# A change to a kernel

A Trainium2 kernel in raw Bass. Each change is traced through the code before it is run; then its result is given, and at the end why.

## The inputs

From the reference program:

~~~python
kernel_name = 'mk_adj_ffn_d1_adj_512_6ccd2b'
~~~

The reference program's inputs, by name, type and shape:

~~~text
x: float32 [3327, 512]
adj: float32 [3327, 3327]
L0_gnn_w: float32 [512, 512]
L0_ffn_gw1: float32 [512, 256]
L0_ffn_gb1: float32 [256]
L0_ffn_gw2: float32 [256, 8]
L0_ffn_gb2: float32 [8]
L0_ffn_we1: float32 [8, 512, 1024]
L0_ffn_be1: float32 [8, 1024]
L0_ffn_we2: float32 [8, 1024, 512]
L0_ffn_be2: float32 [8, 512]
~~~

## The kernel

This version passes the check below. Parts that the changes do not touch are left out, as marked.

~~~python
import concourse.bass as bass
from concourse import mybir
from contextlib import ExitStack
F32 = mybir.dt.float32
F32R = mybir.dt.float32r
BF16 = mybir.dt.bfloat16
I32 = mybir.dt.int32
U32 = mybir.dt.uint32
ALU = mybir.AluOpType
ACT = mybir.ActivationFunctionType
AX = mybir.AxisListType
P = 128
N_TOK = 3327
NT = -(-N_TOK // P)
NP = NT * P
D = 512
DC = D // P
GH = 256
GC = GH // P
E = 8
H = 1024
HC = H // P
TOP_K = 2
EPS = 1e-5
S_ROWS = 256
SJ = S_ROWS // P
CAP = -(-NP // S_ROWS) * S_ROWS
STEPS = (TOP_K * NP + E * (S_ROWS - 1)) // S_ROWS
DUMMY = NP
ROWS = NP + S_ROWS
SLOTS = (E + 1) * CAP
CW = 512
CT = CW // P
NCH = -(-NP // CW)
RING = 4
def build(nc, x, adj, adj_t, w, gw1, gb1, gw2, gb2, we1, be1, we2, be2, out):
    ctx = ExitStack()
    with ctx:
        arena = [-(-nc.sbuf_base // 32) * 32]
        def at(name, shape, dt):
            n = 1
            for k in shape[1:]:
                n *= k
            size = -(-n * (2 if dt == BF16 else 4) // 32) * 32
            t = nc.alloc_sbuf_tensor_at(name, shape, dt, offset=arena[0])
            arena[0] += size
            return t
        def sem(name):
            return ctx.enter_context(nc.semaphore(name))
        ident = at("ident", [P, P], F32)
# ... lines 51 to 106 left out
        pay = at("pay", [P, 2, 2, TOP_K, 2], I32)
# ... lines 108 to 117 left out
        HALF = NP // 2
# ... lines 119 to 123 left out
        def over(name, shape, dt, place):
            return nc.alloc_sbuf_tensor_at(name, shape, dt, offset=place)
# ... lines 126 to 137 left out
        PRE = SLOTS // P
# ... lines 139 to 157 left out
        bank = [ctx.enter_context(nc.psum_tensor(f"bank{b}", [P, 512], F32)) for b in range(8)]
        BY, BG, BS = 4, 6, 7
        L_AT, R_AT, C_AT = 0, 32, 64
        m_dram = nc.dram_tensor("m_dram", (P, CT, D), F32).ap()
        xln = nc.dram_tensor("xln", (ROWS, D), F32).ap()
        lists = nc.dram_tensor("lists", (SLOTS, 2), I32).ap()
# ... lines 164 to 180 left out
        bank_full = sem("bank_full")
        bank_read = sem("bank_read")
        late_st = sem("late_st")
        late_ld = sem("late_ld")
        m_full = sem("m_full")
        w_hi_done = sem("w_hi_done")
        w_lo_done = sem("w_lo_done")
        mt_ready = sem("mt_ready")
        mt_hi_done = sem("mt_hi_done")
        mt_lo_done = sem("mt_lo_done")
        y_ready = sem("y_ready")
        neg_done = sem("neg_done")
        exp_done = sem("exp_done")
        x1_done = sem("x1_done")
        mv2_done = sem("mv2_done")
        rstd2_done = sem("rstd2_done")
# ... lines 197 to 200 left out
        xt_hi_done = sem("xt_hi_done")
        xt_lo_done = sem("xt_lo_done")
        g_ready = sem("g_ready")
        g_done = sem("g_done")
        l_ready = sem("l_ready")
        lc_done = sem("lc_done")
        le_done = sem("le_done")
        pd_done = sem("pd_done")
        pe2_done = sem("pe2_done")
        mask_done = sem("mask_done")
        r_ready = sem("r_ready")
        route_done = sem("route_done")
        list_st = sem("list_st")
        sched_done = sem("sched_done")
        dve_own = sem("dve_own")
        pool_own = sem("pool_own")
        phase1 = sem("phase1")
        lg_ld = sem("lg_ld")
        ly_ld = sem("ly_ld")
        w1_ld = [sem(f"w1_ld{i}") for i in range(4)]
        w2_ld = [sem(f"w2_ld{i}") for i in range(4)]
        be1_ld = sem("be1_ld")
        be2_ld = sem("be2_ld")
        xg_ld = sem("xg_ld")
        xe_ready = sem("xe_ready")
# ... lines 226 to 241 left out
        LATE = 3
        M_AT = {0: 0, 1: 1, 2: 2, LATE: 1, 4: 0, 5: 2, 6: 0}
        turns = [((2, 3), 0, 3), ((0, 1), 0, 6), ((2, 3), 3, 9), ((0, 1), 6, 12), ((2, 3), 9, 15),
                 ((0, 1), 12, 18), ((2, 3), 15, 21), ((0, 1), 18, NT), ((2, 3), 21, NT)]
        units = []
        for cs, j0, j1 in turns:
            units += [(0, j, c, j == j0, j == j1 - 1) for j in range(j0, j1) for c in cs]
        for g in range(1, NCH - 3):
            units += [(g, j, g + 3, j == 0, j == NT - 1) for j in range(NT)]
        NU = len(units)
        N_PAIR = NT // 2
        FIRST = next(u for u, v in enumerate(units) if v[0] == 1)
        def chunk_tiles(c):
            return min(CT, NT - c * CT)
        def bank_no(g, c, i):
            return (c % 2 * CT if g == 0 else 0) + i
        full = [(u, v[2], i) for u, v in enumerate(units) if v[4] for i in range(chunk_tiles(v[2]))]
        number = {(u, i): n + 1 for n, (u, c, i) in enumerate(full)}
        def before_bank(u, b):
            ns = [n + 1 for n, (v, c, i) in enumerate(full) if v < u and bank_no(units[v][0], c, i) == b]
            return ns[-1] if ns else 0
        last_turn = {c: u for u, c, i in full}
        first_turn = {}
        for u, c, i in full:
            first_turn.setdefault(c, u)
        need = {}
        for u, v in enumerate(units):
            need.setdefault(v[1], u)
        row_at = {}
        for j in range(NT):
            row_at.setdefault(max(0, min(4 * (j - 2), need[j] - 2)), []).append(j)
        pair_at, spread = {}, {}
        for p in range(N_PAIR):
            ready = last_turn[2 * p // CT] + 2
            before = pair_at[p - 1] + 5 * spread[p - 1] if p else 0
            pair_at[p] = max(ready, before, FIRST + 1)
            spread[p] = 2 if units[min(pair_at[p], NU - 1)][2] == NCH - 1 else 1
        pair_at[N_PAIR - 1] = NU + 3
        STAGE = {"mt": 0, "y0": 1, "elu0": 2, "y1": 3, "xt0": 4, "elu1": 4, "norm1": 5, "xt1": 6, "gate": 7,
                 "logit": 8, "rank": 9}
        def stage_at(p, name):
            return pair_at[p] + STAGE[name] * spread[p]
        REACT = RING
        def events(stages, shift):
            found = {}
            for p in range(N_PAIR):
                for name, fn in stages:
                    found.setdefault(stage_at(p, name) + shift, []).append((fn, p))
            return found
        def run(found, u):
            for fn, p in found.pop(u, ()):
                fn(p)
        def finish(found):
            for u in sorted(found):
                run(found, u)
        def dinv(t):
            return rs[:, t, 1:2]
        def wait_unit(eng, u):
            if units[u][4]:
                eng.wait_ge(bank_full, number[u, chunk_tiles(units[u][2]) - 1])
            else:
                eng.wait_ge(unit_done, sum(1 for v in units[:u + 1] if not v[4]))
        def m_tile(t):
            return m_raw[:, M_AT[t // CT], t % CT, :]
        block = ctx.enter_context(nc.Block())
        @block.sync
        def _(sp):
            def load_rows(j):
                if j >= 2:
                    sp.wait_ge(xn_done, j - 1)
                sp.dma_start(x_in[:, j % 2, :], x[j * P:(j + 1) * P, :]).then_inc(x_ld[j % 2], 16)
                for h in range(2):
                    n = 2 * j + h
                    if n >= 3:
                        sp.wait_ge(deg_done, n - 2)
                    sp.dma_start(row_in[:, n % 3, :], adj[j * P:(j + 1) * P, h * HALF:(h + 1) * HALF])\
                      .then_inc(row_ld[n % 3], 16)
            def load_weights():
                sp.wait_ge(deg_done, 2 * NT)
                sp.dma_start(w_raw[:, :, :], w.rearrange("(c p) n -> p c n", p=P)).then_inc(w_ld, 16)
                sp.dma_start(gw1_raw[:, :, :], gw1.rearrange("(c p) n -> p c n", p=P)).then_inc(w_ld, 16)
            def load_pair_x(p):
                for q in range(2):
                    if p == 0:
                        sp.wait_ge(xn_done, NT - 1 + q)
                    else:
                        sp.wait_ge(x1_st[q], 16 * p)
                        sp.wait_ge(xl_done, 2 * p - 1 + q)
                    t = 2 * p + q
                    sp.dma_start(x_in[:, q, :], x[t * P:(t + 1) * P, :]).then_inc(x_ld[q], 16)
            def load_late():
                sp.wait_ge(late_st, 16)
                sp.wait_ge(x1_done, 2 * CT)
                sp.dma_start(m_raw[:, M_AT[LATE], :, :], m_dram).then_inc(late_ld, 16)
            post = events([("y0", load_pair_x)], 4)
            post.setdefault(stage_at(3, "rank") + 1, []).append((lambda p: load_late(), None))
            post.setdefault(need[NT - 1] + 8, []).append((lambda p: load_weights(), None))
            for u, (g, j, c, first, last) in enumerate(units):
                run(post, u)
                if u == 0:
                    load_rows(0)
                for jj in row_at.get(u, ()):
                    if jj + 1 < NT:
                        load_rows(jj + 1)
                if u >= RING:
                    sp.wait_ge(a_lo_done, u - RING + 1)
                n = chunk_tiles(c) * P
                sp.dma_start(a_raw[:, u % RING, 0:n],
                             adj_t[j * P:(j + 1) * P, c * CW:c * CW + n]).then_inc(a_ld[u % RING], 16)
                if u == 3:
                    sp.dma_start(gw2_sb[:, :, :], gw2.rearrange("(c p) n -> p c n", p=P)).then_inc(const_ld, 16)
                    sp.dma_start(gb1_sb[:, :], gb1).then_inc(const_ld, 16)
                    sp.dma_start(gb2_sb[:, :], gb2.partition_broadcast(P)).then_inc(const_ld, 16)
            finish(post)
            sp.wait_ge(phase1, 2)
            def step_loads(s, first):
# ... lines 358 to 383 left out
        def _(pool):
            own = [0]
            def link(ins):
                own[0] += 1
                ins.then_inc(pool_own, 1)
                pool.wait_ge(pool_own, own[0])
            pool.memset(ident[:, :], 0.0).then_inc(pool_own, 1)
            pool.memset(ones[:, :], 1.0).then_inc(pool_own, 1)
            pool.memset(ones_bf[:, :], 1.0).then_inc(pool_own, 1)
# ... lines 393 to 415 left out
            def norm_scale(j):
                k = j % 2
                pool.wait_ge(mv_done, j + 1)
                pool.wait_ge(deg_done, 2 * j + 2)
                link(pool.tensor_tensor(pk[:, k, 0:1], mv[:, j, 1:2], ln_add[:, 0:1], ALU.add))
                link(pool.tensor_tensor(deg1[:, k, :], deg[:, j, 0:1], deg[:, j, 1:2], ALU.add))
                link(pool.tensor_tensor(pk[:, k, 1:2], deg1[:, k, :], ln_add[:, 1:2], ALU.add))
                link(pool.tensor_tensor(rs[:, j, :], pk[:, k, :], ln_pow[:, :], ALU.pow))
                pool.tensor_tensor(scl[:, j:j + 1], rs[:, j, 0:1], rs[:, j, 1:2], ALU.mult).then_inc(scl_done, 1)
            def add_self(c):
                for i in range(chunk_tiles(c)):
                    t = c * CT + i
                    m = m_late[:, i, :] if c == LATE else m_tile(t)
                    pool.wait_ge(bank_read, number[last_turn[c], i])
                    if first_turn[c] != last_turn[c]:
                        link(pool.tensor_tensor(m, m, xs_hi[:, t, :].bitcast(F32), ALU.add))
                    pool.tensor_tensor(m, m, xs_lo[:, t, :].bitcast(F32), ALU.add).then_inc(m_full, 1)
                if c == LATE:
                    pool.wait_ge(m_full, (LATE + 1) * CT)
                    pool.dma_start(m_dram, m_late[:, :, :]).then_inc(late_st, 16)
            def norm2(p, q):
                for t in (2 * p + q,):
                    pool.wait_ge(mv2_done, t + 1)
                    link(pool.tensor_tensor(pk2[:, q, :], mv2[:, q, 1:2], ln_add[:, 0:1], ALU.add))
                    pool.tensor_tensor(rstd2[:, q, :], pk2[:, q, :], ln_pow[:, 0:1], ALU.pow).then_inc(rstd2_done, 1)
                    pool.dma_start(out[t * P:(t + 1) * P, :], x_in[:, q, :]).then_inc(x1_st[q], 16)
            def store_rows(p, q):
                for t in (2 * p + q,):
                    pool.wait_ge(xl_done, t + 1)
                    pool.dma_start(xln[t * P:(t + 1) * P, :], x_n[:, q, :]).then_inc(xln_st[q], 16)
            def scatter_lists(p):
                pool.wait_ge(route_done, p + 1)
                if p == 0:
                    pool.wait_ge(pre_st, 48)
                for q in range(2):
                    for k in range(TOP_K):
                        pool.indirect_dma_start(
                            out=lists[:, :], out_offset=bass.IndirectOffsetOnAxis(
                                ap=slot[:, p % 2, q, k:k + 1].bitcast(U32), axis=0),
                            in_=pay[:, p % 2, q, k, :], in_offset=None).then_inc(list_st, 16)
            for j in range(NT):
                norm_scale(j)
            work = []
            for c in range(NCH):
                work.append((last_turn[c] + REACT, 0, add_self, (c,)))
            for p in range(N_PAIR):
                work.append((stage_at(p, "elu0") + REACT, 1, norm2, (p, 0)))
                work.append((stage_at(p, "y1") + REACT, 2, store_rows, (p, 0)))
                work.append((stage_at(p, "elu1") + REACT, 1, norm2, (p, 1)))
                work.append((stage_at(p, "norm1") + REACT, 2, store_rows, (p, 1)))
                work.append((stage_at(p, "rank") + REACT, 3, scatter_lists, (p,)))
            for _, _, fn, args in sorted(work, key=lambda v: v[:2]):
                fn(*args)
            pool.wait_ge(list_st, 16 * 2 * TOP_K * N_PAIR)
            for q in range(2):
                pool.wait_ge(x1_st[q], 16 * N_PAIR)
                pool.wait_ge(xln_st[q], 16 * N_PAIR)
            pool.nop().then_inc(phase1, 1)
            pool.wait_ge(phase1, 2)
            def load_for_y(s):
                row = pool.value_load(sched[0:1, s, 0:1], min_val=0, max_val=SLOTS - S_ROWS)
                ex = pool.value_load(sched[0:1, s, 1:2], min_val=0, max_val=E - 1)
                pool.dma_start(list_y[:, :, :], lists[bass.ds(row, S_ROWS), :]
                               .rearrange("(p j) c -> p j c", p=P)).then_inc(ly_ld, 16)
                pool.dma_start(be2_sb[:, :], be2[bass.ds(ex, 1), :]
                               .rearrange("o n -> (o n)").partition_broadcast(P)).then_inc(be2_ld, 16)
            def gather(s, first):
                pool.wait_ge(lg_ld, 16 * s + 16)
                if not first:
                    pool.wait_ge(xe_ready, SJ * s)
                pool.sem_inc(waited, 1)
                for jj in range(SJ):
                    pool.indirect_dma_start(
                        out=x_g[:, jj, :], out_offset=None, in_=xln[:, :],
                        in_offset=bass.IndirectOffsetOnAxis(
                            ap=list_g[:, jj, 0:1].bitcast(U32), axis=0)).then_inc(xg_ld, 16)
            def add_rows(s):
                for jj in range(SJ):
                    pool.wait_ge(yw_done, SJ * s + jj + 1)
                    pool.sem_inc(waited, 1)
                    pool.indirect_dma_start(
                        out=out[:, :], out_offset=bass.IndirectOffsetOnAxis(
                            ap=list_y[:, jj, 0:1].bitcast(U32), axis=0),
                        in_=y_sb[:, jj, :], in_offset=None, compute_op=ALU.add).then_inc(y_add, 16)
                    pool.wait_ge(y_add, 16 * (SJ * s + jj + 1))
            gather(0, True)
# ... lines 502 to 511 left out
        def _(act):
            def evac_mt(p, q):
                t = 2 * p + q
                act.wait_ge(mt_ready, t + 1)
                if t > 0:
                    act.wait_ge(y_ready, t)
                act.activation(mt_hi[:, :, :], bank[BY + q][:, :].rearrange("p (c n) -> p c n", c=DC),
                               ACT.Copy).then_inc(mt_hi_done, 1)
            def exp_neg(p, q):
                t = 2 * p + q
                act.wait_ge(neg_done, t + 1)
                act.activation(m_tile(t), m_tile(t), ACT.Exp).then_inc(exp_done, 1)
            def evac_xt(p, q):
                if p == 0 and q == 0:
                    act.wait_ge(late_st, 16)
                act.wait_ge(xt_ready, 2 * p + q + 1)
                act.activation(xt_hi[:, :, q * P:(q + 1) * P],
                               bank[BG][:, :].rearrange("p (c n) -> p c n", c=DC),
                               ACT.Copy).then_inc(xt_hi_done, 1)
            def relu_gate(p):
                act.wait_ge(g_ready, p + 1)
                act.wait_ge(const_ld, 48)
                for hb in range(GC):
                    act.activation(g_t[:, hb, :], bank[BG][:, hb * 256:(hb + 1) * 256], ACT.Relu,
                                   bias=gb1_sb[:, hb:hb + 1]).then_inc(g_done, 1)
            def exp_logits(p):
                act.wait_ge(lc_done, p + 1)
                act.activation(le[:, :, :], lc[:, :, :], ACT.Exp).then_inc(le_done, 1)
                act.wait_ge(pd_done, p + 1)
                act.activation(pe2[:, :], pd[:, :], ACT.Exp).then_inc(pe2_done, 1)
            post = events([("mt", lambda p: evac_mt(p, 0)), ("y0", lambda p: evac_mt(p, 1)),
                           ("y0", lambda p: exp_neg(p, 0)), ("y1", lambda p: exp_neg(p, 1)),
                           ("xt0", lambda p: evac_xt(p, 0)), ("xt1", lambda p: evac_xt(p, 1)),
                           ("gate", relu_gate), ("logit", exp_logits)], REACT)
            def split_weights(_):
                act.wait_ge(w_ld, 32)
                act.activation(w_hi[:, :, :], w_raw[:, :, :], ACT.Copy).then_inc(w_hi_done, 1)
                act.activation(gw1_hi[:, :, :], gw1_raw[:, :, :], ACT.Copy).then_inc(w_hi_done, 1)
            post.setdefault(FIRST - 4, []).append((split_weights, None))
            def degree(j):
                for n in (2 * j, 2 * j + 1):
                    act.wait_ge(row_ld[n % 3], 16 * (n // 3 + 1))
                    act.activation(row_in[:, n % 3, :], row_in[:, n % 3, :], ACT.Copy,
                                   accum_out=deg[:, j, n % 2:n % 2 + 1]).then_inc(deg_done, 1)
            def xs_split(j):
                act.wait_ge(xn_done, j + 1)
                act.activation(xs_hi[:, j, :], x_n[:, j % 2, :], ACT.Copy).then_inc(xs_hi_done, 1)
            degree(0)
            for u, (g, j, c, first, last) in enumerate(units):
                run(post, u)
                for jj in row_at.get(u, ()):
                    xs_split(jj)
                    if jj + 1 < NT:
                        degree(jj + 1)
                n = chunk_tiles(c) * P
                act.wait_ge(a_ld[u % RING], 16 * (u // RING + 1))
                if u >= RING:
                    wait_unit(act, u - RING)
                act.activation(a_hi[:, u % RING, 0:n], a_raw[:, u % RING, 0:n], ACT.Copy).then_inc(a_hi_done, 1)
            finish(post)
            act.wait_ge(phase1, 2)
            def w1_split(s, m, first):
                act.wait_ge(w1_ld[m], 16 * s + 16)
                if not first:
                    act.wait_ge(h_ready, HC * (s - 1) + 2 * m + 2)
                act.activation(w1_hi[:, :, m * 256:(m + 1) * 256], w1_raw[:, :, m * 256:(m + 1) * 256],
                               ACT.Copy).then_inc(w1_hi_done, 1)
            def w2_split(s, m, first):
                act.wait_ge(w2_ld[m], 16 * s + 16)
                if not first:
                    if m < 3:
                        act.wait_ge(w2_used, 3 * (s - 1) + m + 1)
                    else:
                        act.wait_ge(ye_ready, SJ * s)
                act.activation(w2_hi[:, 2 * m:2 * m + 2, :], w2_raw[:, 2 * m:2 * m + 2, :],
                               ACT.Copy).then_inc(w2_hi_done, 1)
            def xe_split(s):
                for jj in range(SJ):
                    act.wait_ge(xe_ready, SJ * s + jj + 1)
                    act.activation(xe_hi[:, :, jj * P:(jj + 1) * P],
                                   bank[jj][:, :].rearrange("p (c n) -> p c n", c=DC),
                                   ACT.Copy).then_inc(xe_hi_done, 1)
            def step(s, nxt):
# ... lines 595 to 620 left out
        def _(dve):
            own = [0]
            def link(ins):
                own[0] += 1
                ins.then_inc(dve_own, 1)
                dve.wait_ge(dve_own, own[0])
# ... lines 627 to 631 left out
            link(dve.tensor_copy(base[:, :], base0[:, :]))
            def stats(j):
                dve.wait_ge(x_ld[j % 2], 16 * (j // 2 + 1))
                link(dve.bn_stats(stat6[:, j % 2, :], x_in[:, j % 2, :]))
                dve.bn_aggr(mv[:, j, :], stat6[:, j % 2, :]).then_inc(mv_done, 1)
            def xs_make(j):
                dve.wait_ge(scl_done, j + 1)
                dve.wait_ge(mv_done, j + 1)
                if j >= 2:
                    dve.wait_ge(xs_lo_done, j - 1)
                dve.tensor_scalar(x_n[:, j % 2, :], x_in[:, j % 2, :], mv[:, j, 0:1], scl[:, j:j + 1],
                                  ALU.subtract, ALU.mult).then_inc(xn_done, 1)
            def xs_rest(j):
                dve.wait_ge(xs_hi_done, j + 1)
                dve.tensor_tensor(xs_lo[:, j, :], x_n[:, j % 2, :], xs_hi[:, j, :].bitcast(F32),
                                  ALU.subtract).then_inc(xs_lo_done, 1)
            def read_banks(u):
                g, _, c, _, _ = units[u]
                for i in range(chunk_tiles(c)):
# ... lines 651 to 656 left out
                    if first_turn[c] == last_turn[c]:
                        dve.tensor_tensor(m, src, xs_hi[:, t, :].bitcast(F32), ALU.add).then_inc(bank_read, 1)
                    elif u == first_turn[c]:
                        dve.tensor_copy(m, src).then_inc(bank_read, 1)
                    else:
                        dve.tensor_tensor(m, m, src, ALU.add).then_inc(bank_read, 1)
            def mt_rest(p, q):
                dve.wait_ge(mt_hi_done, 2 * p + q + 1)
                dve.tensor_tensor(mt_lo[:, :, :], bank[BY + q][:, :].rearrange("p (c n) -> p c n", c=DC),
                                  mt_hi[:, :, :].bitcast(F32), ALU.subtract).then_inc(mt_lo_done, 1)
            def neg_part(p, q):
                t = 2 * p + q
                dve.wait_ge(y_ready, t + 1)
                dve.tensor_scalar(m_tile(t), bank[BY + q][:, :], dinv(t), 0.0,
                                  ALU.mult, ALU.min).then_inc(neg_done, 1)
            def elu(p, q):
                t = 2 * p + q
                dve.wait_ge(exp_done, t + 1)
                link(dve.tensor_scalar(m_tile(t), m_tile(t), -1.0, None, ALU.add))
                link(dve.scalar_tensor_tensor(m_tile(t), bank[BY + q][:, :], dinv(t), m_tile(t),
                                              ALU.mult, ALU.max))
                dve.wait_ge(x_ld[q], 16 * (NT // 2 + p + 1))
                dve.tensor_tensor(x_in[:, q, :], m_tile(t), x_in[:, q, :], ALU.add).then_inc(x1_done, 1)
                dve.wait_ge(x1_done, t + 1)
                link(dve.bn_stats(stat6[:, q, :], x_in[:, q, :]))
                dve.bn_aggr(mv2[:, q, :], stat6[:, q, :]).then_inc(mv2_done, 1)
            def norm(p, q):
                t = 2 * p + q
                dve.wait_ge(rstd2_done, t + 1)
                dve.wait_ge(mv2_done, t + 1)
                if p > 0:
                    dve.wait_ge(xln_st[q], 16 * p)
                dve.tensor_scalar(x_n[:, q, :], x_in[:, q, :], mv2[:, q, 0:1], rstd2[:, q, :],
                                  ALU.subtract, ALU.mult).then_inc(xl_done, 1)
            def xt_rest(p, q):
                dve.wait_ge(xt_hi_done, 2 * p + q + 1)
                dve.tensor_tensor(xt_lo[:, :, q * P:(q + 1) * P],
                                  bank[BG][:, :].rearrange("p (c n) -> p c n", c=DC),
                                  xt_hi[:, :, q * P:(q + 1) * P].bitcast(F32),
                                  ALU.subtract).then_inc(xt_lo_done, 1)
            def experts(p):
                dve.wait_ge(l_ready, p + 1)
                dve.wait_ge(const_ld, 48)
                link(dve.tensor_tensor(lg[:, :, :], bank[BS][:, L_AT:L_AT + 2 * E].rearrange("p (q e) -> p q e", q=2),
                                       gb2_sb[:, :].unsqueeze(1).to_broadcast([P, 2, E]), ALU.add))
                link(dve.tensor_reduce(lmax[:, :], lg[:, :, :], AX.X, ALU.max))
                dve.tensor_tensor(lc[:, :, :], lg[:, :, :], lmax[:, :].unsqueeze(2).to_broadcast([P, 2, E]),
                                  ALU.subtract).then_inc(lc_done, 1)
# ... lines 705 to 709 left out
                for q in range(2):
                    link(dve.max(top[:, q, :], prob[:, q, :]))
                dve.tensor_tensor(pd[:, :], top[:, :, 1], top[:, :, 0], ALU.subtract).then_inc(pd_done, 1)
                for q in range(2):
                    link(dve.max_index(topi[:, q, :], top[:, q, :], prob[:, q, :]))
                link(dve.tensor_copy(topf[:, :, :], topi[:, :, :]))
                for q in range(2):
                    for k in range(TOP_K):
                        link(dve.tensor_scalar(hot[:, q, k, :], cols8[:, :], topf[:, q, k:k + 1], None, ALU.is_equal))
                dve.tensor_tensor(mask[:, :, :], hot[:, :, 0, :], hot[:, :, 1, :], ALU.add).then_inc(mask_done, 1)
                dve.wait_ge(pe2_done, p + 1)
                link(dve.tensor_scalar(pden[:, :], pe2[:, :], 1.0, None, ALU.add))
                link(dve.reciprocal(wts[:, :, 0], pden[:, :]))
                link(dve.tensor_tensor(wts[:, :, 1], wts[:, :, 0], pe2[:, :], ALU.mult))
            def slots(p):
                b = p % 2
                dve.wait_ge(r_ready, p + 1)
                link(dve.tensor_tensor(rb[:, :, :], bank[BS][:, R_AT:R_AT + 2 * E].rearrange("p (q e) -> p q e", q=2),
                                       base[:, :].unsqueeze(1).to_broadcast([P, 2, E]), ALU.add))
                link(dve.tensor_tensor(pick[:, :, :, :], hot[:, :, :, :],
                                       rb[:, :, :].unsqueeze(2).to_broadcast([P, 2, TOP_K, E]), ALU.mult))
                link(dve.tensor_reduce(slotf[:, :, :], pick[:, :, :, :], AX.X, ALU.add))
                if p >= 2:
                    dve.wait_ge(list_st, 16 * 2 * TOP_K * (p - 1))
                link(dve.tensor_copy(slot[:, b, :, :], slotf[:, :, :]))
                link(dve.tensor_copy(pay[:, b, :, :, 0],
                                     tok_id[:, 2 * p:2 * p + 2].unsqueeze(2).to_broadcast([P, 2, TOP_K])))
                link(dve.tensor_copy(pay[:, b, :, :, 1].bitcast(F32), wts[:, :, :]))
                dve.tensor_tensor(base[:, :], base[:, :], bank[BS][:, C_AT:C_AT + E], ALU.add).then_inc(route_done, 1)
                dve.wait_ge(route_done, p + 1)
            def rest_weights(_):
                dve.wait_ge(w_hi_done, 2)
                dve.tensor_tensor(w_lo[:, :, :], w_raw[:, :, :], w_hi[:, :, :].bitcast(F32),
                                  ALU.subtract).then_inc(w_lo_done, 1)
                dve.tensor_tensor(gw1_lo[:, :, :], gw1_raw[:, :, :], gw1_hi[:, :, :].bitcast(F32),
                                  ALU.subtract).then_inc(w_lo_done, 1)
            post = events([("mt", lambda p: mt_rest(p, 0)), ("y0", lambda p: neg_part(p, 0)),
                           ("y0", lambda p: mt_rest(p, 1)), ("elu0", lambda p: elu(p, 0)),
                           ("y1", lambda p: neg_part(p, 1)), ("y1", lambda p: norm(p, 0)),
                           ("xt0", lambda p: xt_rest(p, 0)), ("elu1", lambda p: elu(p, 1)),
                           ("norm1", lambda p: norm(p, 1)), ("xt1", lambda p: xt_rest(p, 1)),
                           ("logit", experts), ("rank", slots)], REACT)
            for u in sorted({v for v, _, _ in full}):
                end = u + 1 if units[u][0] == 0 and u + 1 in {v for v, _, _ in full} else u
                post.setdefault(end + RING - 1, []).append((read_banks, u))
            post.setdefault(FIRST - 4, []).append((rest_weights, None))
            stats(0)
            for u, (g, j, c, first, last) in enumerate(units):
                run(post, u)
                for jj in row_at.get(u, ()):
                    if jj + 1 < NT:
                        stats(jj + 1)
                    xs_make(jj)
                    xs_rest(jj)
                n = chunk_tiles(c) * P
                dve.wait_ge(a_hi_done, u + 1)
                dve.tensor_tensor(a_lo[:, u % RING, 0:n], a_raw[:, u % RING, 0:n],
                                  a_hi[:, u % RING, 0:n].bitcast(F32), ALU.subtract).then_inc(a_lo_done, 1)
            finish(post)
            link(dve.tensor_tensor(cnt[:, :], base[:, :], base0[:, :], ALU.subtract))
            link(dve.tensor_scalar(tiles_i[:, :], cnt[:, :], float(S_ROWS - 1), None, ALU.add))
            link(dve.tensor_scalar(tiles_i[:, :], tiles_i[:, :], S_ROWS.bit_length() - 1, None,
                                   ALU.logical_shift_right))
            link(dve.tensor_copy(tiles_f[:, :], tiles_i[:, :]))
# ... lines 774 to 783 left out
            link(dve.tensor_tensor(s_t[:, :], s_i[:, :], s_t[:, :], ALU.subtract))
            link(dve.tensor_scalar(s_t[:, :], s_t[:, :], float(S_ROWS), None, ALU.mult))
            link(dve.tensor_scalar(s_r[:, :, 1], s_e[:, :], float(E - 1), None, ALU.min))
            link(dve.tensor_scalar(s_r[:, :, 0], s_e[:, :], float(CAP), None, ALU.mult))
            link(dve.tensor_tensor(s_r[:, :, 0], s_r[:, :, 0], s_t[:, :], ALU.add))
            dve.tensor_copy(sched[:, :, :], s_r[:, :, :]).then_inc(phase1, 1)
            dve.wait_ge(phase1, 2)
            def w1_rest(s, m):
                dve.wait_ge(w1_hi_done, 4 * s + m + 1)
                dve.tensor_tensor(w1_lo[:, :, m * 256:(m + 1) * 256], w1_raw[:, :, m * 256:(m + 1) * 256],
                                  w1_hi[:, :, m * 256:(m + 1) * 256].bitcast(F32),
                                  ALU.subtract).then_inc(w1_lo_done, 1)
            def w2_rest(s, m):
                dve.wait_ge(w2_hi_done, 4 * s + m + 1)
                dve.tensor_tensor(w2_lo[:, 2 * m:2 * m + 2, :], w2_raw[:, 2 * m:2 * m + 2, :],
                                  w2_hi[:, 2 * m:2 * m + 2, :].bitcast(F32),
                                  ALU.subtract).then_inc(w2_lo_done, 1)
            def xe_rest(s):
                for jj in range(SJ):
                    dve.wait_ge(xe_hi_done, SJ * s + jj + 1)
                    dve.tensor_tensor(xe_lo[:, :, jj * P:(jj + 1) * P],
                                      bank[jj][:, :].rearrange("p (c n) -> p c n", c=DC),
                                      xe_hi[:, :, jj * P:(jj + 1) * P].bitcast(F32),
                                      ALU.subtract).then_inc(xe_lo_done, 1)
            def weigh(s, first):
                dve.wait_ge(be2_ld, 16 * s + 16)
                dve.wait_ge(ly_ld, 16 * s + 16)
                for jj in range(SJ):
                    dve.wait_ge(ye_ready, SJ * s + jj + 1)
                    if not first:
                        dve.wait_ge(y_add, 16 * (SJ * (s - 1) + jj + 1))
                    dve.tensor_tensor(y_sb[:, jj, :], bank[6 + jj][:, :], be2_sb[:, :], ALU.add).then_inc(yb_done, 1)
                    dve.wait_ge(yb_done, SJ * s + jj + 1)
                    dve.tensor_scalar(y_sb[:, jj, :], y_sb[:, jj, :], list_y[:, jj, 1:2].bitcast(F32), None,
                                      ALU.mult).then_inc(yw_done, 1)
            def step(s, nxt, earlier):
                for m in range(4):
                    dve.wait_ge(h_hi_done, 4 * s + m + 1)
                    dve.tensor_tensor(h_lo[:, 2 * m:2 * m + 2, :], bank[2 + m][:, :].rearrange("p (k n) -> p k n", k=2),
                                      h_hi[:, 2 * m:2 * m + 2, :].bitcast(F32), ALU.subtract).then_inc(h_lo_done, 1)
                    if m == 0 and earlier > 0:
                        weigh(s - 1, earlier == 1)
                    if nxt:
# ... lines 827 to 836 left out
            step(0, True, 0)
            step(1, True, 1)
            with dve.Fori(2, STEPS - 1) as s:
                step(s, True, 2)
            step(STEPS - 1, False, 2)
            weigh(STEPS - 1, False)
        @block.tensor
        def _(pe):
            def three(dst, a_h, a_l, b_h, b_l, start, stop):
                pe.matmul(dst, a_h, b_h, start=start, stop=False)
                pe.matmul(dst, a_h, b_l, start=False, stop=False)
                return pe.matmul(dst, a_l, b_h, start=False, stop=stop)
            def transpose_m(p):
                for q in range(2):
                    t = 2 * p + q
                    if t // CT == LATE:
                        pe.wait_ge(late_ld, 16)
                    else:
                        pe.wait_ge(m_full, t + 1)
                    if p == 0:
                        pe.wait_ge(bank_read, before_bank(NU, BY + 3))
                    else:
                        pe.wait_ge(x1_done, t - 1)
                    for d in range(DC):
                        last = pe.transpose(bank[BY + q][:, d * P:(d + 1) * P],
                                            m_tile(t)[:, d * P:(d + 1) * P], ident[:, :])
                    last.then_inc(mt_ready, 1)
            def project(p, q):
                t = 2 * p + q
                pe.wait_ge(mt_lo_done, t + 1)
                pe.wait_ge(w_lo_done, 2)
                for d in range(DC):
                    last = three(bank[BY + q][:, :], mt_hi[:, d, :], mt_lo[:, d, :],
                                 w_hi[:, d, :], w_lo[:, d, :], d == 0, d == DC - 1)
                last.then_inc(y_ready, 1)
            def transpose_x(p, q):
                t = 2 * p + q
                pe.wait_ge(xl_done, t + 1)
                pe.wait_ge(xt_lo_done, t)
                if p > 0:
                    pe.wait_ge(g_done, GC * p)
                for d in range(DC):
                    last = pe.transpose(bank[BG][:, d * P:(d + 1) * P], x_n[:, q, d * P:(d + 1) * P],
                                        ident[:, :])
                last.then_inc(xt_ready, 1)
            def gate(p):
                pe.wait_ge(xt_lo_done, 2 * p + 2)
                for hb in range(GC):
                    for d in range(DC):
                        last = three(bank[BG][:, hb * 256:(hb + 1) * 256],
                                     gw1_hi[:, d, hb * P:(hb + 1) * P], gw1_lo[:, d, hb * P:(hb + 1) * P],
                                     xt_hi[:, d, :], xt_lo[:, d, :], d == 0, d == DC - 1)
                last.then_inc(g_ready, 1)
            def logits(p):
                pe.wait_ge(g_done, GC * (p + 1))
                pe.wait_ge(const_ld, 48)
                if p > 0:
                    pe.wait_ge(route_done, p)
                for q in range(2):
                    for hb in range(GC):
                        last = pe.matmul(bank[BS][:, L_AT + q * E:L_AT + (q + 1) * E], g_t[:, hb, q * P:(q + 1) * P],
                                         gw2_sb[:, hb, :], start=hb == 0, stop=hb == GC - 1)
                last.then_inc(l_ready, 1)
            def ranks(p):
                pe.wait_ge(mask_done, p + 1)
                r = bank[BS]
                pe.matmul(r[:, R_AT:R_AT + E], upper[:, :], mask[:, 0, :], start=True, stop=True)
                pe.matmul(r[:, R_AT + E:R_AT + 2 * E], upper[:, :], mask[:, 1, :], start=True, stop=False)
                pe.matmul(r[:, R_AT + E:R_AT + 2 * E], ones_bf[:, :], mask[:, 0, :], start=False, stop=True)
                pe.matmul(r[:, C_AT:C_AT + E], ones_bf[:, :], mask[:, 0, :], start=True, stop=False)
                pe.matmul(r[:, C_AT:C_AT + E], ones_bf[:, :], mask[:, 1, :], start=False,
                          stop=True).then_inc(r_ready, 1)
            post = events([("mt", transpose_m), ("y0", lambda p: project(p, 0)), ("y1", lambda p: project(p, 1)),
                           ("xt0", lambda p: transpose_x(p, 0)), ("xt1", lambda p: transpose_x(p, 1)), ("gate", gate), ("logit", logits), ("rank", ranks)], 0)
            pe.wait_ge(consts, 1)
            for u, (g, j, c, first, closes) in enumerate(units):
                pe.wait_ge(xs_lo_done, j + 1)
                pe.wait_ge(a_lo_done, u + 1)
                k = u % RING
                for i in range(chunk_tiles(c)):
                    b = bank_no(g, c, i)
                    if first and before_bank(u, b):
                        pe.wait_ge(bank_read, before_bank(u, b))
                    last = three(bank[b][:, :], a_hi[:, k, i * P:(i + 1) * P], a_lo[:, k, i * P:(i + 1) * P],
                                 xs_hi[:, j, :], xs_lo[:, j, :], first, closes)
                    if closes:
                        last.then_inc(bank_full, 1)
                if not closes:
                    last.then_inc(unit_done, 1)
                run(post, u)
            finish(post)
            pe.wait_ge(phase1, 2)
            def transpose_xe(s, first):
                if not first:
                    pe.wait_ge(xe_lo_done, SJ * s)
                for jj in range(SJ):
                    pe.wait_ge(xg_ld, 16 * (SJ * s + SJ))
                    for d in range(DC):
                        last = pe.transpose(bank[jj][:, d * P:(d + 1) * P], x_g[:, jj, d * P:(d + 1) * P],
                                            ident[:, :])
                    last.then_inc(xe_ready, 1)
            def step(s, nxt, first):
                pe.wait_ge(xe_lo_done, SJ * s + SJ)
                for k in range(HC):
# ... lines 941 to 944 left out
                    for d in range(DC):
                        last = three(bank[2 + k // 2][:, k % 2 * 256:k % 2 * 256 + 256],
                                     w1_hi[:, d, k * P:(k + 1) * P], w1_lo[:, d, k * P:(k + 1) * P],
                                     xe_hi[:, d, :], xe_lo[:, d, :], d == 0, d == DC - 1)
                    last.then_inc(h_ready, 1)
                if nxt:
                    transpose_xe(s + 1, False)
                if not first:
                    pe.wait_ge(yw_done, SJ * s)
                for k in range(HC):
# ... lines 955 to 957 left out
                    for jj in range(SJ):
                        last = three(bank[6 + jj][:, :], h_hi[:, k, jj * P:(jj + 1) * P], h_lo[:, k, jj * P:(jj + 1) * P],
                                     w2_hi[:, k, :], w2_lo[:, k, :], k == 0, k == HC - 1)
                        if k == HC - 1:
                            last.then_inc(ye_ready, 1)
                        elif k % 2 and jj == SJ - 1:
                            last.then_inc(w2_used, 1)
            transpose_xe(0, True)
            step(0, True, True)
# ... lines 967 to 969 left out
def kernel(x, adj, L0_gnn_w, L0_ffn_gw1, L0_ffn_gb1, L0_ffn_gw2, L0_ffn_gb2, L0_ffn_we1, L0_ffn_be1,
# ... lines 971 to 994 left out
    args = [nc.dram_tensor(n, a.shape, mb.dt.from_np(a.dtype), kind="ExternalInput").ap() for n, a in arrays.items()]
    args.append(nc.dram_tensor("out_rows", (ROWS, D), F32, kind="ExternalOutput").ap())
# ... lines 997 to 1000 left out
~~~

## The check

Each version is built for the chip and then run in the instruction-level simulator with its race detector on. The run must end, and the outputs must be finite and agree with the reference within bounds. A version can fail by a data race, a semaphore race, a deadlock, NaN or inf, wrong values, a read of memory that it has not written, or a refusal by the build. The simulator fills memory that was never written with NaN and refuses most reads of bytes that still belong to an earlier tile.

## Change 1, to the kernel above

~~~diff
--- before.py
+++ after.py
@@ -267,9 +267,11 @@
         need = {}
         for u, v in enumerate(units):
             need.setdefault(v[1], u)
-        row_at = {}
+        row_at, xs_at = {}, {}
         for j in range(NT):
-            row_at.setdefault(max(0, min(4 * (j - 2), need[j] - 2)), []).append(j)
+            u = need[j] if j < 3 else min(4 * (j - 2) + 1, need[j])
+            xs_at.setdefault(u, []).append(j)
+            row_at.setdefault(max(0, u - 1), []).append(j)
         pair_at, spread = {}, {}
         for p in range(N_PAIR):
             ready = last_turn[2 * p // CT] + 2
@@ -277,8 +279,8 @@
             pair_at[p] = max(ready, before, FIRST + 1)
             spread[p] = 2 if units[min(pair_at[p], NU - 1)][2] == NCH - 1 else 1
         pair_at[N_PAIR - 1] = NU + 3
-        STAGE = {"mt": 0, "y0": 1, "elu0": 2, "y1": 3, "xt0": 4, "elu1": 4, "norm1": 5, "xt1": 6, "gate": 7,
-                 "logit": 8, "rank": 9}
+        STAGE = {"mt0": 0, "mt1": 1, "y0": 1, "elu0": 2, "y1": 3, "elu1": 4, "norm1": 5, "xt0": 5, "xt1": 7,
+                 "gate": 8, "logit": 9, "rank": 10}
         def stage_at(p, name):
             return pair_at[p] + STAGE[name] * spread[p]
         REACT = RING
@@ -338,11 +340,8 @@
             post.setdefault(need[NT - 1] + 8, []).append((lambda p: load_weights(), None))
             for u, (g, j, c, first, last) in enumerate(units):
                 run(post, u)
-                if u == 0:
-                    load_rows(0)
                 for jj in row_at.get(u, ()):
-                    if jj + 1 < NT:
-                        load_rows(jj + 1)
+                    load_rows(jj)
                 if u >= RING:
                     sp.wait_ge(a_lo_done, u - RING + 1)
                 n = chunk_tiles(c) * P
@@ -539,7 +538,7 @@
                 act.activation(le[:, :, :], lc[:, :, :], ACT.Exp).then_inc(le_done, 1)
                 act.wait_ge(pd_done, p + 1)
                 act.activation(pe2[:, :], pd[:, :], ACT.Exp).then_inc(pe2_done, 1)
-            post = events([("mt", lambda p: evac_mt(p, 0)), ("y0", lambda p: evac_mt(p, 1)),
+            post = events([("mt0", lambda p: evac_mt(p, 0)), ("mt1", lambda p: evac_mt(p, 1)),
                            ("y0", lambda p: exp_neg(p, 0)), ("y1", lambda p: exp_neg(p, 1)),
                            ("xt0", lambda p: evac_xt(p, 0)), ("xt1", lambda p: evac_xt(p, 1)),
                            ("gate", relu_gate), ("logit", exp_logits)], REACT)
@@ -556,13 +555,12 @@
             def xs_split(j):
                 act.wait_ge(xn_done, j + 1)
                 act.activation(xs_hi[:, j, :], x_n[:, j % 2, :], ACT.Copy).then_inc(xs_hi_done, 1)
-            degree(0)
             for u, (g, j, c, first, last) in enumerate(units):
                 run(post, u)
                 for jj in row_at.get(u, ()):
+                    degree(jj)
+                for jj in xs_at.get(u, ()):
                     xs_split(jj)
-                    if jj + 1 < NT:
-                        degree(jj + 1)
                 n = chunk_tiles(c) * P
                 act.wait_ge(a_ld[u % RING], 16 * (u // RING + 1))
                 if u >= RING:
@@ -743,22 +741,20 @@
                                   ALU.subtract).then_inc(w_lo_done, 1)
                 dve.tensor_tensor(gw1_lo[:, :, :], gw1_raw[:, :, :], gw1_hi[:, :, :].bitcast(F32),
                                   ALU.subtract).then_inc(w_lo_done, 1)
-            post = events([("mt", lambda p: mt_rest(p, 0)), ("y0", lambda p: neg_part(p, 0)),
-                           ("y0", lambda p: mt_rest(p, 1)), ("elu0", lambda p: elu(p, 0)),
+            post = events([("mt0", lambda p: mt_rest(p, 0)), ("y0", lambda p: neg_part(p, 0)),
+                           ("mt1", lambda p: mt_rest(p, 1)), ("elu0", lambda p: elu(p, 0)),
                            ("y1", lambda p: neg_part(p, 1)), ("y1", lambda p: norm(p, 0)),
                            ("xt0", lambda p: xt_rest(p, 0)), ("elu1", lambda p: elu(p, 1)),
                            ("norm1", lambda p: norm(p, 1)), ("xt1", lambda p: xt_rest(p, 1)),
                            ("logit", experts), ("rank", slots)], REACT)
             for u in sorted({v for v, _, _ in full}):
-                end = u + 1 if units[u][0] == 0 and u + 1 in {v for v, _, _ in full} else u
-                post.setdefault(end + RING - 1, []).append((read_banks, u))
+                post.setdefault(u + RING - 1, []).append((read_banks, u))
             post.setdefault(FIRST - 4, []).append((rest_weights, None))
-            stats(0)
             for u, (g, j, c, first, last) in enumerate(units):
                 run(post, u)
                 for jj in row_at.get(u, ()):
-                    if jj + 1 < NT:
-                        stats(jj + 1)
+                    stats(jj)
+                for jj in xs_at.get(u, ()):
                     xs_make(jj)
                     xs_rest(jj)
                 n = chunk_tiles(c) * P
@@ -846,21 +842,20 @@
                 pe.matmul(dst, a_h, b_h, start=start, stop=False)
                 pe.matmul(dst, a_h, b_l, start=False, stop=False)
                 return pe.matmul(dst, a_l, b_h, start=False, stop=stop)
-            def transpose_m(p):
-                for q in range(2):
-                    t = 2 * p + q
-                    if t // CT == LATE:
-                        pe.wait_ge(late_ld, 16)
-                    else:
-                        pe.wait_ge(m_full, t + 1)
-                    if p == 0:
-                        pe.wait_ge(bank_read, before_bank(NU, BY + 3))
-                    else:
-                        pe.wait_ge(x1_done, t - 1)
-                    for d in range(DC):
-                        last = pe.transpose(bank[BY + q][:, d * P:(d + 1) * P],
-                                            m_tile(t)[:, d * P:(d + 1) * P], ident[:, :])
-                    last.then_inc(mt_ready, 1)
+            def transpose_m(p, q):
+                t = 2 * p + q
+                if t // CT == LATE:
+                    pe.wait_ge(late_ld, 16)
+                else:
+                    pe.wait_ge(m_full, t + 1)
+                if p == 0:
+                    pe.wait_ge(bank_read, before_bank(NU, BY + 3))
+                else:
+                    pe.wait_ge(x1_done, t - 1)
+                for d in range(DC):
+                    last = pe.transpose(bank[BY + q][:, d * P:(d + 1) * P],
+                                        m_tile(t)[:, d * P:(d + 1) * P], ident[:, :])
+                last.then_inc(mt_ready, 1)
             def project(p, q):
                 t = 2 * p + q
                 pe.wait_ge(mt_lo_done, t + 1)
@@ -906,7 +901,8 @@
                 pe.matmul(r[:, C_AT:C_AT + E], ones_bf[:, :], mask[:, 0, :], start=True, stop=False)
                 pe.matmul(r[:, C_AT:C_AT + E], ones_bf[:, :], mask[:, 1, :], start=False,
                           stop=True).then_inc(r_ready, 1)
-            post = events([("mt", transpose_m), ("y0", lambda p: project(p, 0)), ("y1", lambda p: project(p, 1)),
+            post = events([("mt0", lambda p: transpose_m(p, 0)), ("mt1", lambda p: transpose_m(p, 1)),
+                           ("y0", lambda p: project(p, 0)), ("y1", lambda p: project(p, 1)),
                            ("xt0", lambda p: transpose_x(p, 0)), ("xt1", lambda p: transpose_x(p, 1)), ("gate", gate), ("logit", logits), ("rank", ranks)], 0)
             pe.wait_ge(consts, 1)
             for u, (g, j, c, first, closes) in enumerate(units):
~~~

### Trace

1. The diff, hunk by hunk.
- Hunk 1: `row_at` is rebuilt and `xs_at` is added. Row j gets `u = need[j] if j < 3 else min(4*(j-2)+1, need[j])` for the xs work and `max(0, u-1)` for load, degree and stats.
- Hunk 2: `STAGE` splits "mt" into "mt0"=0 and "mt1"=1. "xt0" moves to 5, "xt1" to 7, "gate" 8, "logit" 9, "rank" 10. The pair pitch `5 * spread` is unchanged.
- Hunk 3: SP runs `load_rows(jj)` at `row_at`; it touches `x_in`, `row_in`, `xn_done`, `deg_done`.
- Hunks 4 and 5: ACT events renamed; `degree` at `row_at`, `xs_split` at `xs_at`.
- Hunk 6: DVE events renamed; `read_banks` at `u + RING - 1`; `stats` at `row_at`, `xs_make` and `xs_rest` at `xs_at`.
- Hunks 7 and 8: PE `transpose_m(p, q)` becomes one event per q, on banks `BY + q`.

2. Constants. NT = 26, NCH = 7, N_PAIR = 13, RING = REACT = 4. Group 0 has 2×26×2 = 104 units, so FIRST = 104; groups 1 to 3 add 78, so NU = 182. Turns start at u = 0, 6, 18, 30, 42, 54, 66, 78, 94. This gives need[0..2] = 0, 2, 4; need[3..8] = 18, 20, ..., 28; need[9..14] = 42..52; need[15..17] = 66..70; need[18..25] = 78..92, except that rows 18 to 20 already come at 72, 74, 76 in the turn from 66.

3. New rows. xs_at: j=0→0, 1→2, 2→4, 3→5, 4→9, 5→13, then 4j−7 while below need[j]; j=8 gives min(25, 28) = 25, j=25 gives min(93, 92) = 92. row_at: 0→0, 1→1, 2→3, 3→4, 4→8. For j=24, min(89, 90) = 89.

4. Is `x_in[:, j % 2]` overwritten early? `load_rows(j)` waits `xn_done >= j - 1`, which is `xs_make(j-2)`. Row 3 loads at SP u=4 and needs `xs_make(1)` at DVE u=2, which comes before any wait on SP u=4. `row_in` is held by `deg_done >= n - 2`. `mv` and `scl` are indexed by j. `xs_make(j)` keeps `xs_lo_done >= j - 1` for `x_n`. These close.

5. Can the opening lock? DVE u=0: `stats(0)`, `xs_make(0)` needs `scl_done >= 1`, which needs `deg_done >= 2` from `degree(0)` at ACT u=0, ahead of `xs_split(0)`. ACT u=4: `degree(3)` needs row 3, which SP issues at u=4 before `a_lo_done >= 1`; its `deg_done >= 5` (n=7) comes from `degree(2)` at ACT u=3. Then `xs_split(2)` needs `xs_make(2)` at DVE u=4, after `stats(3)`, which needs only the load of row 3. ACT's `wait_unit(act, 0)` needs PE unit 0, fed at u=0. PE unit u needs `xs_lo_done >= j + 1`, written at DVE u ≤ need[j]. No cycle.

6. `read_banks` of the first closing unit of each group 0 turn comes earlier by one. Closing units 4 and 5 are now read at DVE 7 and 8. `read_banks(4)` needs PE unit 4, which needs `a_lo_done >= 5` from DVE u=4. The turn from 18 waits `bank_read` for banks read long before. The head of `read_banks` is left out and is not guessed at. `bank_read` is still counted in unit order.

7. Pair timing. last_turn: chunk 0 at 92, chunk 1 at 93, chunk 2 at 102, chunk 3 at 103. pair_at[0] = max(94, 0, 105) = 105, pair_at[1] = 110, pair_at[2] = 115, with spread 1 since those units belong to chunk 4. Call pair_at[0] P = 105.

8. Event order within a slot. `events` loops over p outermost, so in a shared slot the lower p runs first, and within one p the list order holds. PE runs `post` after its unit u; ACT and DVE run it before unit u, shifted by 4.

9. The mt split. On PE slot P+1: `transpose_m(0, 1)` then `project(0, 0)`. On ACT slot P+5: `evac_mt(0, 1)` waits `y_ready >= 1`, given by `project(0, 0)`, which waits `mt_lo_done >= 1` from `mt_rest(0, 0)` at DVE P+4. DVE P+5: `neg_part(0, 0)` then `mt_rest(0, 1)`. `mt_hi` and `mt_lo` stay guarded by `y_ready`. This chain is sound.

10. PE order on `bank[BG]` with the new stages. Pair 0: xt0 at 110, xt1 at 112, gate at 113, logit 114, rank 115. Pair 1: mt0 110, y1 113, xt0 115, xt1 117, gate 118. Is `transpose_x(1, 0)` at 115 behind `gate(0)` at 113? Yes. It waits `g_done >= 2`, from `relu_gate(0)` at ACT 117, and `xt_lo_done >= 2`, from `xt_rest(0, 1)` at DVE 116. ACT reaches slot 117 after unit 116, whose `wait_unit(act, 112)` is met. PE at post 115 has finished unit 115. No cycle there.

11. Is `x_n[:, 0]` overwritten before PE reads it? `norm(1, 0)` is at DVE 110+3+4 = 117 and waits `rstd2_done`, `mv2_done` and `xln_st[0] >= 16`. None names `xt_ready`. `transpose_x(0, 0)` reads `x_n[:, 0]` at PE 110. DVE runs `xt_rest(0, 0)` at 114, waiting `xt_hi_done >= 1`, which follows `xt_ready >= 1`. That wait on DVE precedes 117 and orders the write.

12. The same for q=1. `transpose_x(0, 1)` reads `x_n[:, 1]` at PE 112; `xt_rest(0, 1)` at DVE 116 waits `xt_hi_done >= 2`; `norm(1, 1)` is at 110+5+4 = 119. Ordered.

13. `xt_hi` and `xt_lo`. `evac_xt(1, 0)` follows `transpose_x(1, 0)`, which waits `g_done >= 2`, after `gate(0)` completed. `g_t` rewritten by `relu_gate(1)` follows `g_ready >= 2`, from matmuls behind `logits(0)` on PE; the Trainium skill, "TensorE: Matmul & The Clock Gate", states that matmuls finish in program order.

14. Routing chain. DVE `experts(0)` at 118, `slots(0)` at 119, where it shares the slot with `xt_rest(1, 0)` and `norm(1, 1)` and runs first. `ranks(0)` at PE 115 waits `mask_done` from DVE 118, which needs only `a_hi_done` up to unit 117; ACT unit 117 waits PE unit 113. `slots(0)` needs `ranks(0)`, which needs nothing from DVE 119. In slot 115 PE runs `ranks(0)`, `transpose_x(1, 0)`, `transpose_m(2, 0)`; the last waits `x1_done >= 3`, from `elu(1, 0)` at DVE 116.

15. SP and Pool. `load_pair_x(1)` at SP 115 waits `xl_done >= 2` from `norm(0, 1)` at DVE 114, an unchanged stage. `load_late` moves from stage 3 rank+1 = 130 to 131 and waits `x1_done >= 8`, `elu(3, 1)` at DVE 128. pair_at: 120, 125, 130, 135 for p = 3 to 6, so `transpose_m(6, 0)` at PE 135 needs `late_ld`; SP reaches 131 in time. `scatter_lists(p)` moves one slot later, to 119 for p=0, after `slots(0)` in the same slot and before `store_rows(1, 1)`? The key (119, 2) sorts `store_rows(1, 1)` first; it needs `norm(1, 1)`, which does not wait on `scatter_lists(0)`. `slots(2)` at 129 waits `list_st`, posted earlier.

16. Spread change and tail. With spread 2 the stages only widen; pair 12 at 185 runs in `finish` in sorted slots with the same relative order. `load_weights` at need[25]+8 = 100 is unchanged and follows `degree(25)` at ACT 91.

17. Weighing. No cycle and no unguarded buffer was found. The riskiest access is `norm(p+1, q)` writing `x_n` against the later `transpose_x` read, closed by `dve.wait_ge(xt_hi_done, 2 * p + q + 1)`. Some risk remains in the SBUF overlays and `read_banks`, which are left out. The forecast is a pass.

Verdict before the run: it passes the check (chance of passing: 72 in 100).

### Result

The version failed with a semaphore race.

~~~text
SemaphoreRace: DVE (I-5111) waits for semaphore $157 list_st >= 704, which can be met by Pool (I-1617) (incremented it to 656), Pool (I-1620) (incremented it to 672), Pool (I-1623) (incremented it to 688), Pool (I-1626) (incremented it to 704) and also by Pool (I-1634) (incremented it to 720), Pool (I-1637) (incremented it to 736), Pool (I-1640) (incremented it to 752), Pool (I-1643) (incremented it to 768): on hardware the wait may pass after either.
~~~

## Trying a fix

At 64 per pair, `list_st >= 704` is `slots(12)` on DVE. It counts `scatter_lists(0)` to `(10)`; 656 to 704 belong to pair 10, the uncounted 720 to 768 to pair 11. `scatter_lists(11)` needs only `route_done >= 12` from `slots(11)`, so nothing orders it after that wait or after pair 10's increments. Formerly `scatter_lists(10)`, slot 179, preceded `store_rows(11, 1)`, 181, whose `xln_st[1]` DVE awaits in `norm(12, 1)`: likely the cover. `"rank": 10` moves it to 181, where sort key 3 puts it behind that store's 2. Earlier pairs likely keep cover through later stores; pair 12 has no successor. A repair must order each scatter after the preceding one. A wait in `scatter_lists` does so for all pairs, whatever the slots.

~~~diff
--- before.py
+++ after.py
@@ -445,4 +445,6 @@
             def scatter_lists(p):
                 pool.wait_ge(route_done, p + 1)
+                if p > 0:
+                    pool.wait_ge(list_st, 16 * 2 * TOP_K * p)
                 if p == 0:
                     pool.wait_ge(pre_st, 48)
~~~

Pair 11's scatters now follow a Pool wait for 704, so their increments come after all that `slots(12)` counts; the same holds for every pair. The new wait for `64 * p` counts only scatters already issued on Pool, and later ones follow it in program order, so it can neither race nor close a cycle. What remains is a fault hidden behind the first, in the left-out overlays or the tail. Chance of passing: 88 in 100.

The patched version passed the check.

The run confirms that the new Pool wait closes the race; it was not run on a chip. It cures the fault, but neighbouring pairs' scatters no longer overlap. "A repair must order each scatter after the preceding one" is too strong: one semaphore per `p % 2` buffer would also do, or a sort key that issues the scatter ahead of the store in slot 181. That this store was the old cover is read from the printed code; no run tested it.

## Why change 1 failed

The Trainium skill, "DMA: Bandwidth & Descriptors", gives the rule: with two DMAs in flight on one semaphore, early engines of the later one can fill the count. By the same page a GpSimd DMA's engines each post after their earlier writes, which likely protected these lines while an awaited store stood behind the scatter. On a chip, `slots(12)` could overwrite `slot[:, 0]` and `pay[:, 0]` while `scatter_lists(10)` still reads them.

The trace in hindsight. Step 15 stopped short: "`slots(2)` at 129 waits `list_st`, posted earlier." It treated the wait as a deadlock question and assumed that the count identifies `scatter_lists(p-2)`. The same step saw that the key "(119, 2) sorts `store_rows(1, 1)` first" but did not ask what the old order had guaranteed.

Step 16, "With spread 2 the stages only widen", gave only the start of pair 12, 185, and no stage slot for pairs 10 to 12. Working those out, and noting that there is no pair 13, would have shown the gap that the patched version closes. In these pairs, whose spread is 2, `scatter_lists` moves two slots later, not the one slot of step 15. Step 17 then named `x_n` as the riskiest access and missed `slot` and `pay`.

Step 2 has wrong `need` values: need[3..5] = 12, 14, 16, need[9..11] = 36, 38, 40 and need[15..17] = 60, 62, 64. The `xs_at` values of step 3 do not change. Step 6 is also wrong that the turn from 18 waits for "banks read long before": those banks are filled by units 16 and 17 and read at DVE 19 and 20, though no lock follows. In step 14, `mask_done` does not need "only `a_hi_done` up to unit 117": `experts(0)` also waits `l_ready`, from `logits(0)` at PE 114; no lock follows there either.

To carry over. When a schedule change moves a DMA or a wait, recheck every wait on a semaphore that two transfers in flight can raise: find what proves the older transfer complete while the newer one can be in flight. Run that check with real slots for the last trip, where waits from the following trip do not exist.
